# A change to a kernel

A Trainium2 kernel in Tile. Each change is traced through the code before it is run; then its result is given, and at the end why.

## The kernel

This version passes the check below. Parts that the changes do not touch are left out, as marked.

~~~python
import math
from contextlib import ExitStack, contextmanager
import concourse.bass as bass
import concourse.tile as tile
from concourse import mybir
from concourse.masks import make_identity
from concourse._compat import with_exitstack
FP = mybir.dt.float32
BF = mybir.dt.bfloat16
U32 = mybir.dt.uint32
AF = mybir.ActivationFunctionType
ALU = mybir.AluOpType
AX = mybir.AxisListType
ENGINES = (mybir.EngineType.PE, mybir.EngineType.Activation, mybir.EngineType.DVE, mybir.EngineType.Pool)
P = 128
QB = 512
# ... lines 17 to 19 left out
def in_order(tc):
    traced = tc.nc.cur_bb.bb.instructions
    start = len(traced)
    yield
    last = {}
    for i in traced[start:]:
        if i.engine not in ENGINES:
            continue
        if i.engine in last:
            tc.add_manual_dep(i, last[i.engine].name,
                              mybir.DependencyInfo(mybir.DependencyClass.NoSync, mybir.DependencyReason.DATA),
                              reason="in_order")
        last[i.engine] = i
class Later:
    def __init__(self):
        self.waiting = []
    def put(self, slots, work):
        self.waiting.append([slots, work])
    def slot(self):
# ... lines 39 to 42 left out
        for _, work in due:
            work()
    def finish(self):
        while self.waiting:
            self.slot()
def steps(stream, count):
    for _ in range(count):
        if next(stream, StopIteration) is StopIteration:
            return False
    return True
@with_exitstack
def two_layers(ctx: ExitStack, tc: tile.TileContext, x, Wa, Wx, ba, bx, Lam,
               Wq, bq, Wk, bk, Wv, bv, Wr, br, Wo, bo,
               Wq1, bq1, Wk1, bk1, Wv1, bv1, Wo1, bo1,
               W_r, W_k, W_v, mu_r, mu_k, out):
    nc = tc.nc
    PE, ACT, DVE, POOL, SP = nc.tensor, nc.scalar, nc.vector, nc.gpsimd, nc.sync
    B, T, D = x.shape
    assert D == 2 * P and T % 1024 == 0
    NT = T // P
    NQ = T // QB
# ... lines 64 to 72 stand in the diff
    c1 = ctx.enter_context(tc.tile_pool(name="c1", bufs=2))
# ... lines 74 to 97 stand in the diff
        for q in range(NQ):
            SP.dma_start(rows_of(both, 4 * q, 4), src[:, 4 * q:4 * q + 4, :])
        return both
    def rows_of(both, n, count):
        n0 = n % (NT // 2)
        return both[n // (NT // 2)][:, n0:n0 + count, :]
    x_next = load_x(0)
    ident = const.tile([P, P], FP, tag="ident", name="ident")
    make_identity(nc, ident)
    mean_w = const.tile([P, P], FP, tag="mean_w", name="mean_w")
    POOL.memset(mean_w, 1.0 / T)
    ident_b = const.tile([P, P], BF, tag="ident_b", name="ident_b")
    DVE.tensor_copy(ident_b, ident)
    cmask = const.tile([P, P], BF, tag="cmask", name="cmask")
    POOL.memset(cmask, 0.0)
    POOL.affine_select(out=cmask, in_=cmask, compare_op=ALU.is_ge, fill=MASKED, base=0,
# ... lines 114 to 121 stand in the diff
        ACT.dma_start(t, w.rearrange("(c p) f -> p c f", p=P))
        return t
    def load_row(v, name):
        t = const.tile([P, v.shape[0]], FP, tag=name, name=name)
# ... lines 126 to 151 stand in the diff
    wr, br_b = load_w(Wr, "wr"), load_row(br, "br_b")
# ... lines 153 to 159 stand in the diff
        POOL.memset(t, 0.0)
        for c in range(2):
            POOL.tensor_copy(t[:, c, :].rearrange("p (h s) -> p h s", s=32)[:, :, 0:DH1],
# ... lines 163 to 169 stand in the diff
        t = const.tile([P, 2, D], FP, tag=name, name=name)
        ps = bank().rearrange("p (c d) -> p c d", c=2)
        for c in range(2):
            for d in range(2):
                PE.transpose(ps[:, c, d * P:(d + 1) * P], n[:, d, c * P:(c + 1) * P], ident)
# ... lines 175 to 227 stand in the diff
                    PE.transpose(ps[:, i * P:(i + 1) * P], y[:, q * QB + i * P:q * QB + (i + 1) * P], ident)
# ... lines 229 to 249 stand in the diff
        top = sm.tile([P, 8], FP, tag="top", name=f"top_{b}")
        idx = sm.tile([P, 8], U32, tag="idx", name=f"idx_{b}")
        DVE.max(top, dist)
# ... lines 253 to 315 stand in the diff
            for c in range(2):
                for i in range(2):
# ... lines 318 to 347 stand in the diff
                self.pT = half_tile(f"pT_{self.name}").rearrange("p (n q) -> p n q", q=P)
            for i in range(2):
                tr = bank()
                for n in range(4):
                    PE.transpose(tr[:, n * P:(n + 1) * P], self.p[j][:, i, n * P:(n + 1) * P], ident)
                n0 = 8 * i + 4 * j
                (DVE.tensor_copy if i == 0 else ACT.copy)(self.pT[:, n0:n0 + 4, :],
                                                          tr.rearrange("p (n q) -> p n q", q=P))
        def weigh(self):
            acc = bank()
            N = NT // 2
            for n in range(N):
                for i in range(2):
                    PE.matmul(acc[i * DH:(i + 1) * DH, 0:P], lhsT=self.v[i][:, n, self.k * DH:(self.k + 1) * DH],
                              rhs=self.pT[:, 8 * i + n, :], start=(n == 0), stop=(n == N - 1))
            self.o = c1.tile([P, P], FP, tag="o", name=f"o_{self.name}")
            ACT.copy(self.o, acc[:, 0:P])
            self.rc = sm.tile([P, 1], FP, tag="rc", name=f"rc_{self.name}")
            DVE.tensor_reduce(self.rc, self.sums, AX.X, ALU.add)
            DVE.reciprocal(self.rc, self.rc)
        def project(self):
            ps = bank()
# ... lines 370 to 398 stand in the diff
                second.weigh()
# ... lines 400 to 412 stand in the diff
        for q in range(NQ):
            blk = slice(q * QB, (q + 1) * QB)
            for w, bias, dst in ((wq1, bq1_c, qT), (wk1, bk1_c, kT)):
                ps = own_bank()
                for c in range(2):
                    PE.matmul(ps, lhsT=w[:, c, g * P:(g + 1) * P], rhs=xT[c][:, blk],
                              start=(c == 0), stop=(c == 1))
# ... lines 420 to 427 stand in the diff
                t = 2 * n + i
# ... lines 429 to 439 stand in the diff
            self.own = kc == q
            self.n = (t + 1) * P if self.own else QB
            self.qs = slice(q * QB + t * P, q * QB + (t + 1) * P)
            self.ks = slice(kc * QB, kc * QB + self.n)
            self.qT, self.kT, self.mx, self.s = qT, kT, mx[:, t, :, kc:kc + 1], [None] * 4
        def scores(self, h):
            self.s[h] = own_bank()
            PE.matmul(self.s[h][:, 0:self.n], lhsT=self.qT[strip(h), self.qs], rhs=self.kT[strip(h), self.ks],
                      start=True, stop=not self.own)
            if not self.own:
                self.reduce(h)
        def mask(self):
            for h in range(4):
                PE.matmul(self.s[h][:, self.n - P:self.n], lhsT=ident_b, rhs=cmask, start=False, stop=True)
            for h in range(4):
                self.reduce(h)
        def reduce(self, h):
            DVE.tensor_reduce(self.mx[:, h, :], self.s[h][:, 0:self.n], AX.X, ALU.max)
    class Weights:
        def __init__(self, q, t, g, qT, kT, vs, acc):
# ... lines 460 to 466 stand in the diff
            c0 = self.c0
            if self.p[h // 2] is None:
                self.p[h // 2] = pex.tile([P, 2, QB], FP, tag="p", name=f"p1_{h // 2}")
            p, s = self.p[h // 2], own_bank()
            PE.matmul(s[:, c0:QB], lhsT=self.kT[strip(h), self.ks],
                      rhs=self.qT[strip(h), self.q0 + c0:self.q0 + QB], start=True, stop=True)
            ACT.activation(p[:, h % 2, c0:QB], s[:, c0:QB], AF.Exp, scale=SC1)
            if self.own and h % 2 == 1:
                POOL.affine_select(out=p[:, :, c0:c0 + P], in_=p[:, :, c0:c0 + P], compare_op=ALU.is_ge,
                                   fill=0.0, base=0, pattern=[[0, 2], [1, P]], channel_multiplier=-1)
        def weigh(self, lo, hi):
# ... lines 478 to 494 stand in the diff
                for q in range(NQ):
                    mx = sm.tile([P, 4, 4, q + 1], FP, tag="mx1", name=f"mx1_{b}_{g}_{q}",
                                 padded_shape=[P, 4, 4, NQ])
                    for t in range(4):
                        for kc in range(q + 1):
                            yield Maxima(q, t, kc, *qk[g], mx)
                            if q == NQ - 1 and g + 1 < NG and (t * (q + 1) + kc) % 2 == 1:
                                later.put(1, lambda p=projecting[g + 1]: steps(p, 1))
                    turn_maxima(g, q, mx)
        def turn_maxima(g, q, mx):
            nm, qT = nms[q % 2], qk[g][0]
            DVE.tensor_reduce(nm.rearrange("p t (h s) -> p t h s", s=32)[:, :, :, DH1:DH1 + 1], mx,
                              AX.X, ALU.max, negate=True)
            def rest():
                ps = own_bank()
                for t in range(4):
                    PE.transpose(ps[:, t * P:(t + 1) * P], nm[:, t, :], ident)
                blk = slice(q * QB, (q + 1) * QB)
                DVE.tensor_tensor(qT[:, blk], ps, qT[:, blk], ALU.add)
            later.put(1, rest)
        def attending():
            for g in range(NG):
                for q in range(NQ):
                    for t in range(4 * q + 4):
                        yield g, q, Weights(q, t, g, *qk[g], vs, acc)
        def divide(g, q):
            o = c2_tile(f"o1_{b}_{g}_{q}")
            ACT.copy(o, acc)
            def rest():
                tp = own_bank()
                for t in range(4):
                    PE.transpose(tp[:, t * P:(t + 1) * P], o[:, t * P:(t + 1) * P], ident)
                tp = tp.rearrange("p (t h s) -> p t h s", h=4, s=32)
                rc = sm.tile([P, 4, 4, 1], FP, tag="rc1", name=f"rc1_{b}_{g}_{q}")
                DVE.reciprocal(rc, tp[:, :, :, DH1:DH1 + 1])
                to = rows_of(vals, 4 * q, 4)[:, :, g * 64:(g + 1) * 64]
# ... lines 531 to 538 stand in the diff
            g, q, unit = before
            if unit.last:
                divide(g, q)
        ms = maxima()
        valuing = values1(b, xT, vs)
        for _ in range(4 * NQ + 2):
            m = next(ms)
            for h in range(4):
                m.scores(h)
            if m.own:
                m.mask()
# ... lines 550 to 556 stand in the diff
                    for h in range(4):
                        m.scores(h)
                    m.mask()
                groups = ((), (2, 0, 3, 1))
            else:
                groups = ((2, 3), (0, 1))
            for half_, heads in enumerate(groups):
                for h in heads:
                    w.scores(h)
                    if m is not None and not m.own:
                        m.scores((h + 2) % 4)
                if before is not None:
                    lo, hi = (half_, half_ + 1) if not before[2].first else (0, 2 * half_)
                    before[2].weigh(lo * QB // 2, hi * QB // 2)
                    if half_ == 1:
# ... lines 572 to 585 stand in the diff
            m = c4_tile(f"{n}_{b}_{q}")
            lo = 1 if q == 0 else 0
            for c in range(2):
                if lo:
                    POOL.memset(m[:, c, 0:1], 0.0)
                DVE.tensor_scalar(m[:, c, lo:QB], xT[c][:, q * QB - 1 + lo:(q + 1) * QB - 1],
                                  om[:, c:c + 1], None, ALU.mult)
                DVE.scalar_tensor_tensor(m[:, c, :], xT[c][:, q * QB:(q + 1) * QB], mu[:, c:c + 1],
                                         m[:, c, :], ALU.mult, ALU.add)
            mixed.append(m)
            yield
        xr, xk = mixed
        ka = c4_tile(f"ka_{b}_{q}")
        for d in range(2):
            ps = own_bank()
            for c in range(2):
                PE.matmul(ps, lhsT=w_kT[:, c, d * P:(d + 1) * P], rhs=xk[:, c, :], start=(c == 0), stop=(c == 1))
            ACT.activation(ka[:, d, :], ps, AF.Relu)
            POOL.tensor_tensor(ka[:, d, :], ka[:, d, :], ka[:, d, :], ALU.mult)
            yield
        av = c4_tile(f"av_{b}_{q}")
        for c in range(2):
# ... lines 608 to 614 stand in the diff
            for i in range(2):
                t = 2 * u + i
                ts_ = slice(t * P, (t + 1) * P)
                o = slice(i * D, (i + 1) * D)
                for c in range(2):
                    PE.matmul(rr[:, o], lhsT=xr[:, c, ts_], rhs=w_rT[:, c, :], start=(c == 0), stop=(c == 1))
                for c in range(2):
                    PE.matmul(ar[:, o], lhsT=av[:, c, ts_], rhs=wo1[:, c, :], start=(c == 0), stop=(c == 1))
# ... lines 623 to 630 stand in the diff
            DVE.tensor_tensor(xs, ar, xs, ALU.add)
# ... lines 632 to 655 stand in the diff
        'L1_attn_W_q', 'L1_attn_b_q', 'L1_attn_W_k', 'L1_attn_b_k', 'L1_attn_W_v', 'L1_attn_b_v',
        'L1_attn_W_o', 'L1_attn_b_o',
        'L1_ffn_W_r', 'L1_ffn_W_k', 'L1_ffn_W_v', 'L1_ffn_mu_r', 'L1_ffn_mu_k']
def kernel(**inputs):
    import numpy as _np
    import concourse.bacc as _bacc
    import concourse.tile as _tile
    from concourse import mybir as _mybir
    from concourse.bass_utils import run_bass_kernel_spmd as _run
    nc = _bacc.Bacc("TRN2", target_bir_lowering=False, num_devices=1)
    arrays, args = {}, []
    for name in _INS:
        a = _np.ascontiguousarray(inputs[name])
        arrays[f"in_{name}_dram"] = a
        args.append(nc.dram_tensor(f"in_{name}_dram", a.shape, _mybir.dt.from_np(a.dtype), kind="ExternalInput").ap())
    shape = inputs['L0_attn_x'].shape
    args.append(nc.dram_tensor("out_0_dram", shape, _mybir.dt.float32, kind="ExternalOutput").ap())
# ... lines 673 to 676 left out
~~~

## The check

Each version is built for the chip and then run in the instruction-level simulator with its race detector on. The run must end, and the outputs must be finite and agree with the reference within bounds. A version can fail by a data race, a semaphore race, a deadlock, NaN or inf, wrong values, a read of memory that it has not written, or a refusal by the build. The simulator fills memory that was never written with NaN and refuses most reads of bytes that still belong to an earlier tile. Tile gives a tile its slot at its first write; tiles of one tag take their slots in the order in which the code first writes them, while other ready work may be reordered; a deadlock over slots is found when the kernel is built. The race detector takes semaphore waits and drains, with what follows from them, as order. Queue order serves between TensorE's matmuls and transposes, except in the row-tile case below; on another engine it does not order a compute instruction's write after an earlier compute instruction's read, whatever the distance. It also counts as data races, when nothing orders them, two engines on one PSUM bank and 32-partition quadrant, reads included; two matmuls from different row tiles of one tiling mode into one bank and quadrant; and two Pool instructions in which different Q7 cores both read or both write the same 16 partitions, the cores being counted from each operand's start partition. A wait on an engine's compute instruction covers its earlier compute instructions. Most reads of SBUF or PSUM bytes last written under another tensor's name are refused, padding included.

## Change 1, to the kernel above

~~~diff
--- before.py
+++ after.py
@@ -64,9 +64,10 @@
     NH, NA, DH = 16, 4, 64
     NG, DH1 = 4, 16
     SC0 = 1.0 / math.sqrt(DH)
+    LN8 = math.log(8.0)
     SC1 = 1.0 / math.sqrt(DH1)
     const = ctx.enter_context(tc.tile_pool(name="const", bufs=1))
-    half = ctx.enter_context(tc.tile_pool(name="half", bufs=14))
+    half = ctx.enter_context(tc.tile_pool(name="half", bufs=15))
     pex = ctx.enter_context(tc.tile_pool(name="pex", bufs=4))
     c4 = ctx.enter_context(tc.tile_pool(name="c4", bufs=4))
     c2 = ctx.enter_context(tc.tile_pool(name="c2", bufs=2))
@@ -74,24 +75,20 @@
     hw = ctx.enter_context(tc.tile_pool(name="hw", bufs=NA))
     sm = ctx.enter_context(tc.tile_pool(name="sm", bufs=2))
     psum = ctx.enter_context(tc.tile_pool(name="psum", bufs=1, space=bass.MemoryType.PSUM))
-    pairs = [psum.tile([P, 2, QB], FP, tag=f"ps{i}", name=f"ps{i}") for i in range(4)]
-    banks = [pairs[i // 2][:, i % 2, :] for i in range(8)]
+    banks = [psum.tile([P, QB], FP, tag=f"bank{i}", name=f"bank{i}") for i in range(8)]
     def half_tile(name):
         return half.tile([P, T], FP, tag="half", name=name)
     def c4_tile(name):
         return c4.tile([P, 2, QB], FP, tag="c4", name=name)
     def c2_tile(name):
         return c2.tile([P, QB], FP, tag="c2", name=name)
-    turn = {"pair": 0, "bank": 0, "own": 0}
-    def score_pair():
-        turn["pair"] = (turn["pair"] + 1) % 2
-        return pairs[turn["pair"]]
+    turn = {"high": 0, "seven": 0}
     def bank():
-        turn["bank"] = (turn["bank"] + 1) % 4
-        return banks[4 + turn["bank"]]
+        turn["high"] = (turn["high"] + 1) % 4
+        return banks[4 + turn["high"]]
     def own_bank():
-        turn["own"] = (turn["own"] + 1) % 7
-        return banks[turn["own"]]
+        turn["seven"] = (turn["seven"] + 1) % 7
+        return banks[turn["seven"]]
     def load_x(b):
         src = x[b].rearrange("(n p) d -> p n d", p=P)
         both = [half_tile(f"x_{b}_{i}").rearrange("p (n d) -> p n d", d=D) for i in range(2)]
@@ -114,8 +111,12 @@
                        pattern=[[-1, P]], channel_multiplier=1)
     eps_c = const.tile([P, 1], FP, tag="eps", name="eps_c")
     POOL.memset(eps_c, EPS)
-    one_c = const.tile([P, 1], FP, tag="one", name="one_c")
-    POOL.memset(one_c, 1.0)
+    quarter_c = const.tile([P, 1], FP, tag="quarter", name="quarter_c")
+    POOL.memset(quarter_c, 0.25)
+    heads_row = const.tile([P, NH], FP, tag="heads_row", name="heads_row")
+    POOL.iota(heads_row, pattern=[[1, NH]], base=0, channel_multiplier=0,
+              allow_small_or_imprecise_dtypes=True)
+    DVE.memset(banks[7], 0.0)
     def load_w(w, name, pool=None, tag=None):
         cols = w.shape[1]
         t = (pool or const).tile([P, 2, cols], FP, tag=tag or name, name=name)
@@ -126,26 +127,37 @@
         ACT.dma_start(t, v.partition_broadcast(P))
         return t
     wa, wx = load_w(Wa, "wa"), load_w(Wx, "wx")
-    rows = c4.tile([14, P], FP, tag="c4", name="rows")
+    rows = c4.tile([18, P], FP, tag="c4", name="rows")
     POOL.memset(rows, 0.0)
-    for i, v in enumerate((ba, bx, Lam, mu_r, mu_k)):
+    for i, v in enumerate((ba, bx, Lam, mu_r, mu_k, bo, bv1)):
         ACT.dma_start(rows[2 * i:2 * i + 2, :], v.rearrange("(c p) -> c p", p=P))
-    ACT.dma_start(rows[10:14, :].rearrange("g (j s) -> g j s", s=32)[:, :, 0:DH1],
+    ACT.dma_start(rows[14:18, :].rearrange("g (j s) -> g j s", s=32)[:, :, 0:DH1],
                   bq1.rearrange("(g j d) -> g j d", j=4, d=DH1))
     rowk = c4.tile([NG, P], FP, tag="c4", name="rowk")
     POOL.memset(rowk, 0.0)
     POOL.memset(rowk.rearrange("g (j s) -> g j s", s=32)[:, :, DH1:DH1 + 1], 1.0)
     ACT.dma_start(rowk.rearrange("g (j s) -> g j s", s=32)[:, :, 0:DH1],
                   bk1.rearrange("(g j d) -> g j d", j=4, d=DH1))
-    cols = const.tile([P, 18], FP, tag="cols", name="cols")
+    rowb = c4.tile([3 * NH, P], FP, tag="c4", name="rowb")
+    for i, v in enumerate((bq, bk, bv)):
+        for j in range(2):
+            ACT.dma_start(rowb[i * NH:(i + 1) * NH, j * DH:(j + 1) * DH], v.rearrange("(h d) -> h d", d=DH))
+    cols = const.tile([P, 22 + 3 * NH], FP, tag="cols", name="cols")
     pv = bank()
-    PE.transpose(pv[:, 0:14], rows, ident[:14, :14])
-    PE.transpose(pv[:, 14:18], rowk, ident[:NG, :NG])
-    DVE.tensor_copy(cols, pv[:, 0:18])
-    ba_c, bx_c, mu_rc, mu_kc = cols[:, 0:2], cols[:, 2:4], cols[:, 6:8], cols[:, 8:10]
-    bq1_c, bk1_c = cols[:, 10:14], cols[:, 14:18]
+    PE.transpose(pv[:, 0:18], rows, ident[:18, :18])
+    PE.transpose(pv[:, 18:22], rowk, ident[:NG, :NG])
+    PE.transpose(pv[:, 22:22 + 3 * NH], rowb, ident[:3 * NH, :3 * NH])
+    DVE.tensor_copy(cols, pv[:, 0:22 + 3 * NH])
+    mu_rc, mu_kc, bo_c, bv1_c = cols[:, 6:8], cols[:, 8:10], cols[:, 10:12], cols[:, 12:14]
+    bq1_c, bk1_c = cols[:, 14:18], cols[:, 18:22]
+    head_biases = cols[:, 22:22 + 3 * NH].rearrange("p (v h) -> p v h", h=NH)
+    half_b = const.tile([P, 4], FP, tag="half_b", name="half_b")
+    DVE.tensor_scalar(half_b, cols[:, 0:4], 0.5, None, ALU.mult)
+    ba_c, bx_c = half_b[:, 0:2], half_b[:, 2:4]
     a_c = const.tile([P, 2], FP, tag="a_c", name="a_c")
     ACT.activation(a_c, cols[:, 4:6], AF.Sigmoid)
+    ACT.activation(a_c, a_c, AF.Ln)
+    DVE.tensor_scalar(a_c, a_c, -0.5 * LN8, None, ALU.add)
     omm = const.tile([P, 4], FP, tag="omm", name="omm")
     DVE.tensor_scalar(omm, cols[:, 6:10], -1.0, 1.0, ALU.mult, ALU.add)
     omm_r, omm_k = omm[:, 0:2], omm[:, 2:4]
@@ -153,7 +165,6 @@
     wo2 = const.tile([P, NA, D], FP, tag="wo2", name="wo2")
     for i in range(2):
         ACT.dma_start(wo2[i * DH:(i + 1) * DH, :, :], Wo.rearrange("(k d) e -> d k e", d=DH))
-    bo_b = load_row(bo, "bo_b")
     def padded(w, name):
         n = load_w(w, name + "_n", c4, "c4")
         t = const.tile([P, 2, NG * P], FP, tag=name, name=name)
@@ -163,7 +174,7 @@
                              n[:, c, :].rearrange("p (h d) -> p h d", d=DH1))
         return t
     wq1, wk1 = padded(Wq1, "wq1"), padded(Wk1, "wk1")
-    wv1, bv1_b = load_w(Wv1, "wv1"), load_row(bv1, "bv1_b")
+    wv1 = load_w(Wv1, "wv1")
     wo1, bo1_b = load_w(Wo1, "wo1"), load_row(bo1, "bo1_b")
     def transposed(w, name):
         n = load_w(w, name + "_n", c4, "c4")
@@ -175,53 +186,65 @@
         DVE.tensor_copy(t, ps)
         return t
     w_rT, w_kT, w_vT = transposed(W_r, "w_rT"), transposed(W_k, "w_kT"), transposed(W_v, "w_vT")
+    DVE.tensor_scalar(w_vT, w_vT, 0.5, None, ALU.mult)
     nms = []
     for i in range(2):
         nm = const.tile([P, 4, P], FP, tag=f"nm{i}", name=f"nm{i}")
         POOL.memset(nm, 0.0)
         nms.append(nm)
-    def normed_T(xt, name):
-        st = sm.tile([P, NT, 6], FP, tag="st", name=f"st_{name}")
-        mv = sm.tile([P, NT, 2], FP, tag="mv", name=f"mv_{name}")
-        for t in range(NT):
-            DVE.bn_stats(st[:, t, :], rows_of(xt, t, 1)[:, 0, :])
-            DVE.bn_aggr(mv[:, t, :], st[:, t, :])
-        rs = sm.tile([P, NT], FP, tag="rs", name=f"rs_{name}")
-        ACT.activation(rs, mv[:, :, 1:2].rearrange("p n o -> p (n o)"), AF.Sqrt, bias=eps_c)
-        DVE.reciprocal(rs, rs)
-        xT = [half_tile(f"xT_{name}_{c}") for c in range(2)]
-        for q in range(NQ):
-            xn = c4_tile(f"xn_{name}_{q}").rearrange("p a (b d) -> p (a b) d", d=D)
+    class Norm:
+        def __init__(self, xt, name, bank):
+            self.xt, self.name, self.bank = xt, name, bank
+            self.st = sm.tile([P, NT, 6], FP, tag="st", name=f"st_{name}")
+            self.mv = sm.tile([P, NT, 2], FP, tag="mv", name=f"mv_{name}")
+            self.rs = sm.tile([P, NT], FP, tag="rs", name=f"rs_{name}")
+            self.xT = [half_tile(f"xT_{name}_{c}") for c in range(2)]
+        def stats(self, t):
+            DVE.bn_stats(self.st[:, t, :], rows_of(self.xt, t, 1)[:, 0, :])
+            DVE.bn_aggr(self.mv[:, t, :], self.st[:, t, :])
+        def root(self, t, n):
+            ACT.activation(self.rs[:, t:t + n], self.mv[:, t:t + n, 1:2].rearrange("p n o -> p (n o)"),
+                           AF.Sqrt, bias=eps_c)
+        def inverse(self, t, n):
+            DVE.reciprocal(self.rs[:, t:t + n], self.rs[:, t:t + n])
+        def rows(self, q, i0, i1):
+            if i0 == 0:
+                self.xn = c4_tile(f"xn_{self.name}_{q}").rearrange("p a (b d) -> p (a b) d", d=D)
+            for i in range(i0, i1):
+                t = 4 * q + i
+                DVE.tensor_scalar(self.xn[:, i, :], rows_of(self.xt, t, 1)[:, 0, :], self.mv[:, t, 0:1],
+                                  self.rs[:, t:t + 1], ALU.subtract, ALU.mult)
+        def turn(self, q, c, copy):
+            ps = self.bank()
             for i in range(4):
-                t = 4 * q + i
-                DVE.tensor_scalar(xn[:, i, :], rows_of(xt, t, 1)[:, 0, :], mv[:, t, 0:1], rs[:, t:t + 1],
-                                  ALU.subtract, ALU.mult)
-            for c in range(2):
-                ps = bank()
-                for i in range(4):
-                    PE.transpose(ps[:, i * P:(i + 1) * P], xn[:, i, c * P:(c + 1) * P], ident)
-                (ACT.copy if c == 0 else DVE.tensor_copy)(xT[c][:, q * QB:(q + 1) * QB], ps)
-        return xT
-    def recurrence(b, xT, xt):
+                PE.transpose(ps[:, i * P:(i + 1) * P], self.xn[:, i, c * P:(c + 1) * P], ident)
+            copy(self.xT[c][:, q * QB:(q + 1) * QB], ps)
+    def recurrence(b, xT, xt, added):
+        hs = []
         for h in range(2):
             at, bt, y = (half_tile(f"{n}_{b}_{h}") for n in ("at", "bt", "y"))
+            hs.append((at, bt, y))
             for w, bias, dst in ((wa, ba_c, at), (wx, bx_c, bt)):
                 for q in range(NQ):
                     ps = bank()
                     for c in range(2):
                         PE.matmul(ps, lhsT=w[:, c, h * P:(h + 1) * P], rhs=xT[c][:, q * QB:(q + 1) * QB],
                                   start=(c == 0), stop=(c == 1))
-                    ACT.activation(dst[:, q * QB:(q + 1) * QB], ps, AF.Sigmoid, bias=bias[:, h:h + 1])
+                    ACT.activation(dst[:, q * QB:(q + 1) * QB], ps, AF.Tanh, bias=bias[:, h:h + 1], scale=0.5)
                     yield
-            ACT.activation(at, at, AF.Exp, scale=-math.log(8.0))
-            DVE.tensor_scalar(at, at, a_c[:, h:h + 1], None, ALU.mult)
-            POOL.tensor_tensor(bt, bt, xT[h], ALU.mult)
-            POOL.tensor_tensor(y, at, at, ALU.mult)
-            ACT.activation(y, y, AF.Sqrt, bias=one_c, scale=-1.0)
-            POOL.tensor_tensor(bt, bt, y, ALU.mult)
-            yield
+            ACT.activation(at, at, AF.Exp, scale=-0.5 * LN8, bias=a_c[:, h:h + 1])
+            DVE.scalar_tensor_tensor(bt, bt, 1.0, xT[h], ALU.add, ALU.mult)
+            ACT.activation(y, at, AF.Square)
+            yield
+        for at, bt, y in hs:
+            ACT.activation(y, y, AF.Sqrt, bias=quarter_c, scale=-0.25)
+        yield
+        for h, (at, bt, y) in enumerate(hs):
+            DVE.tensor_tensor(bt, bt, y, ALU.mult)
             DVE.tensor_tensor_scan(y, at, bt, 0.0, ALU.mult, ALU.add)
-            yield
+            DVE.tensor_scalar(y, y, added[:, h:h + 1], None, ALU.add)
+            yield
+        for h, (at, bt, y) in enumerate(hs):
             for q in range(NQ):
                 ps = bank()
                 for i in range(4):
@@ -229,21 +252,27 @@
                 xs = rows_of(xt, 4 * q, 4)[:, :, h * P:(h + 1) * P]
                 DVE.tensor_tensor(xs, ps.rearrange("p (n d) -> p n d", d=P), xs, ALU.add)
                 yield
-    def choose(b, xT):
+    class Chosen:
+        pass
+    def choose(b, xT, ch):
         s = sm.tile([P, 2], FP, tag="xsum", name=f"xsum_{b}")
         for c in range(2):
             DVE.tensor_reduce(s[:, c:c + 1], xT[c], AX.X, ALU.add)
-        ws = sm.tile([P, 2, NH], FP, tag="ws", name=f"ws_{b}")
-        ps = bank()
+            yield
+        ws = sm.tile([P, 2, NH], FP, tag="ws", name=f"ws_{b}", bufs=1)
         for c in range(2):
             DVE.tensor_scalar(ws[:, c, :], wr[:, c, :], s[:, c:c + 1], None, ALU.mult)
+        yield
+        ps = own_bank()
         for c in range(2):
             PE.matmul(ps[:, 0:NH], lhsT=mean_w, rhs=ws[:, c, :], start=(c == 0), stop=(c == 1))
         dist = sm.tile([P, NH], FP, tag="dist", name=f"dist_{b}")
         DVE.tensor_tensor(dist, ps[:, 0:NH], br_b, ALU.add)
         m = sm.tile([P, 4], FP, tag="gm", name=f"gm_{b}")
         DVE.tensor_reduce(m[:, 0:1], dist, AX.X, ALU.max, negate=True)
+        yield
         ACT.activation(dist, dist, AF.Exp, bias=m[:, 0:1])
+        yield
         DVE.tensor_reduce(m[:, 1:2], dist, AX.X, ALU.add)
         DVE.reciprocal(m[:, 1:2], m[:, 1:2])
         DVE.tensor_scalar(dist, dist, m[:, 1:2], None, ALU.mult)
@@ -253,63 +282,78 @@
         DVE.max_index(idx, top, dist)
         g = sm.tile([P, 5], FP, tag="g", name=f"g_{b}")
         DVE.tensor_scalar(m[:, 2:3], top[:, 0:1], -1.0, None, ALU.mult)
+        yield
         ACT.activation(g[:, 0:NA], top[:, 0:NA], AF.Exp, bias=m[:, 2:3])
         ACT.activation(g[:, 4:5], m[:, 2:3], AF.Exp)
+        wq_v, wk_v, wv_v = (w.rearrange("(c p) f -> p c f", p=P) for w in (Wq, Wk, Wv))
+        ch.wv = hw.tile([P, 2, NA * DH], FP, tag="wv", name=f"wv_{b}", bufs=1)
+        ch.wq, ch.wk = [], []
+        for k in range(NA):
+            h = nc.values_load(idx[0:1, k:k + 1], engines=[mybir.EngineType.SP],
+                               min_val=0, max_val=NH - 1)
+            sel = bass.ds(h * DH, DH)
+            wq_ = hw.tile([P, 2, DH], FP, tag="wq", name=f"wq_{b}_{k}")
+            wk_ = hw.tile([P, 2, DH], FP, tag="wk", name=f"wk_{b}_{k}")
+            SP.dma_start(wq_, wq_v[:, :, sel])
+            SP.dma_start(wk_, wk_v[:, :, sel])
+            SP.dma_start(ch.wv[:, :, k * DH:(k + 1) * DH], wv_v[:, :, sel])
+            ch.wq.append(wq_)
+            ch.wk.append(wk_)
+        yield
         DVE.tensor_reduce(m[:, 3:4], g[:, 0:NA], AX.X, ALU.add)
         DVE.tensor_scalar(g[:, 4:5], g[:, 4:5], float(NH - NA), m[:, 3:4], ALU.mult, ALU.add)
         DVE.reciprocal(g[:, 4:5], g[:, 4:5])
         DVE.tensor_scalar(g[:, 0:NA], g[:, 0:NA], g[:, 4:5], None, ALU.mult)
-        heads = []
-        wq_v, wk_v, wv_v = (w.rearrange("(c p) f -> p c f", p=P) for w in (Wq, Wk, Wv))
-        wv_ = hw.tile([P, 2, NA * DH], FP, tag="wv", name=f"wv_{b}", bufs=1)
-        bv_ = hw.tile([P, NA * DH], FP, tag="bv", name=f"bv_{b}", bufs=1)
+        at = sm.tile([P, NA], FP, tag="at_", name=f"at_{b}")
+        DVE.tensor_copy(at, idx[:, 0:NA])
+        hot = sm.tile([P, NA, NH], FP, tag="hot", name=f"hot_{b}", bufs=1)
+        DVE.tensor_tensor(hot, at.unsqueeze(2).to_broadcast([P, NA, NH]),
+                          heads_row.unsqueeze(1).to_broadcast([P, NA, NH]), ALU.is_equal)
+        ch.bias = sm.tile([P, 3, NA], FP, tag="bias", name=f"bias_{b}")
+        yield
+        for i in range(3):
+            pick = sm.tile([P, NA, NH], FP, tag="pick", name=f"pick_{b}_{i}", bufs=1)
+            DVE.tensor_tensor(pick, hot, head_biases[:, i, :].unsqueeze(1).to_broadcast([P, NA, NH]), ALU.mult)
+            DVE.tensor_reduce(ch.bias[:, i, :], pick, AX.X, ALU.add)
+            DVE.tensor_tensor(ch.bias[:, i, :], ch.bias[:, i, :], g[:, 0:NA], ALU.mult)
+        DVE.tensor_scalar(ch.bias[:, 0, :], ch.bias[:, 0, :], SC0, None, ALU.mult)
+        yield
+        ps = own_bank()
+        for c in range(2):
+            for k in range(NA):
+                PE.matmul(ps[:, c:c + 1], lhsT=wo2[0:DH, k, c * P:(c + 1) * P], rhs=ch.bias[0:DH, 2, k:k + 1],
+                          start=(k == 0), stop=(k == NA - 1))
+        ch.added = sm.tile([P, 2], FP, tag="added", name=f"added_{b}")
+        DVE.tensor_tensor(ch.added, ps[:, 0:2], bo_c, ALU.add)
+        yield
         for k in range(NA):
-            h = nc.values_load(idx[0:1, k:k + 1], engines=[mybir.EngineType.SP],
-                               min_val=0, max_val=NH - 1)
-            sel = bass.ds(h * DH, DH)
-            own = slice(k * DH, (k + 1) * DH)
-            wq_ = hw.tile([P, 2, P], FP, tag="wq", name=f"wq_{b}_{k}")
-            wk_ = hw.tile([P, 2, DH], FP, tag="wk", name=f"wk_{b}_{k}")
-            bqk = hw.tile([P, 2], FP, tag="bqk", name=f"bqk_{b}_{k}")
-            for i in range(2):
-                half_ = slice(i * DH, (i + 1) * DH)
-                SP.dma_start(wq_[:, :, half_], wq_v[:, :, sel])
-                SP.dma_start(bqk[half_, 0:1], bq[sel].rearrange("(d o) -> d o", o=1))
-                SP.dma_start(bqk[half_, 1:2], bk[sel].rearrange("(d o) -> d o", o=1))
-            SP.dma_start(wk_, wk_v[:, :, sel])
-            SP.dma_start(wv_[:, :, own], wv_v[:, :, sel])
-            SP.dma_start(bv_[:, own], bv[sel].partition_broadcast(P))
-            gk = g[:, k:k + 1]
+            gk, wq_, wk_, own = g[:, k:k + 1], ch.wq[k], ch.wk[k], slice(k * DH, (k + 1) * DH)
             DVE.tensor_scalar(wq_, wq_, gk, SC0, ALU.mult, ALU.mult)
-            DVE.tensor_scalar(bqk[:, 0:1], bqk[:, 0:1], gk, SC0, ALU.mult, ALU.mult)
-            DVE.tensor_scalar(bqk[:, 1:2], bqk[:, 1:2], gk, None, ALU.mult)
             DVE.tensor_scalar(wk_, wk_, gk, None, ALU.mult)
-            DVE.tensor_scalar(wv_[:, :, own], wv_[:, :, own], gk, None, ALU.mult)
-            DVE.tensor_scalar(bv_[:, own], bv_[:, own], gk, None, ALU.mult)
-            heads.append((wq_, wk_, bqk))
-        return heads, wv_, bv_
+            DVE.tensor_scalar(ch.wv[:, :, own], ch.wv[:, :, own], gk, None, ALU.mult)
+            yield
     HT = T // 2
     NJ = HT // QB
-    def values0(b, xT, wv_, bv_):
-        v = [half_tile(f"v0_{b}_{i}").rearrange("p (n f) -> p n f", f=NA * DH) for i in range(2)]
+    def values0(b, xT, wv_, v):
         for n in range(NT // 2):
-            ps = bank().rearrange("p (n d) -> p n d", n=2)
+            ps = bank()
             for i in range(2):
                 t = 2 * n + i
                 for c in range(2):
-                    PE.matmul(ps[:, i, :], lhsT=xT[c][:, t * P:(t + 1) * P], rhs=wv_[:, c, :],
+                    PE.matmul(ps[:, i * D:(i + 1) * D], lhsT=xT[c][:, t * P:(t + 1) * P], rhs=wv_[:, c, :],
                               start=(c == 0), stop=(c == 1))
-            DVE.tensor_tensor(rows_of(v, 2 * n, 2), ps,
-                              bv_.unsqueeze(1).to_broadcast([P, 2, NA * DH]), ALU.add)
-        return v
-    def project0(b, k, xT, head, qT, kT):
-        wq_, wk_, bqk = head
+            (DVE.tensor_copy if n % 2 else ACT.copy)(rows_of(v, 2 * n, 2), ps.rearrange("p (n d) -> p n d", d=D))
+            yield
+    def project0(b, k, xT, ch, qT, kT):
+        wq_, wk_ = ch.wq[k], ch.wk[k]
         for q in range(NQ):
             blk = slice(q * QB, (q + 1) * QB)
             ps = bank()
             for c in range(2):
-                PE.matmul(ps, lhsT=wq_[:, c, :], rhs=xT[c][:, blk], start=(c == 0), stop=(c == 1))
-            ACT.activation(qT[:, blk], ps, AF.Identity, bias=bqk[:, 0:1])
+                for i in range(2):
+                    PE.matmul(ps[i * DH:(i + 1) * DH, :], lhsT=wq_[:, c, :], rhs=xT[c][:, blk],
+                              start=(c == 0), stop=(c == 1))
+            ACT.activation(qT[:, blk], ps, AF.Identity, bias=ch.bias[:, 0, k:k + 1])
             yield
         for j in range(NJ):
             ps = bank()
@@ -318,30 +362,32 @@
                     k0 = i * HT + j * QB
                     PE.matmul(ps[i * DH:(i + 1) * DH, :], lhsT=wk_[:, c, :], rhs=xT[c][:, k0:k0 + QB],
                               start=(c == 0), stop=(c == 1))
-            ACT.activation(kT[:, j * QB:(j + 1) * QB], ps, AF.Identity, bias=bqk[:, 1:2])
+            ACT.activation(kT[:, j * QB:(j + 1) * QB], ps, AF.Identity, bias=ch.bias[:, 1, k:k + 1])
             yield
     class Tile0:
         def __init__(self, b, k, t, qT, kT, v, xt):
             self.name = f"{b}_{k}_{t}"
             self.k, self.t, self.qT, self.kT, self.v, self.xt = k, t, qT, kT, v, xt
-            self.s, self.p = [], []
+            self.p = []
         def scores(self, j):
-            s = score_pair()
-            self.s.append(s)
             if j == 0:
-                self.mx = sm.tile([P, NJ], FP, tag="mx0", name=f"mx0_{self.name}")
+                self.mx = sm.tile([P, 2 * NJ], FP, tag="mx0", name=f"mx0_{self.name}")
             for i in range(2):
                 half_ = slice(i * DH, (i + 1) * DH)
-                PE.matmul(s[:, i, :], lhsT=self.qT[half_, self.t * P:(self.t + 1) * P],
+                PE.matmul(banks[2 * j + i], lhsT=self.qT[half_, self.t * P:(self.t + 1) * P],
                           rhs=self.kT[half_, j * QB:(j + 1) * QB], start=True, stop=True)
-            DVE.tensor_reduce(self.mx[:, j:j + 1], s, AX.XY, ALU.max)
+            for i in range(2):
+                n = 2 * j + i
+                DVE.tensor_reduce(self.mx[:, n:n + 1], banks[n], AX.X, ALU.max)
         def exponentials(self):
             nm = sm.tile([P, 1], FP, tag="nm0", name=f"nm0_{self.name}")
             DVE.tensor_reduce(nm, self.mx, AX.X, ALU.max, negate=True)
-            self.sums = sm.tile([P, NJ], FP, tag="sums", name=f"sums_{self.name}", bufs=4)
+            self.sums = sm.tile([P, 2 * NJ], FP, tag="sums", name=f"sums_{self.name}", bufs=4)
             for j in range(NJ):
                 p = pex.tile([P, 2, QB], FP, tag="p", name=f"p0_{self.name}_{j}")
-                ACT.activation(p, self.s[j], AF.Exp, bias=nm, accum_out=self.sums[:, j:j + 1])
+                for i in range(2):
+                    n = 2 * j + i
+                    ACT.activation(p[:, i, :], banks[n], AF.Exp, bias=nm, accum_out=self.sums[:, n:n + 1])
                 self.p.append(p)
         def turn(self, j):
             if j == 0:
@@ -370,29 +416,54 @@
             PE.matmul(ps[:, 0:D], lhsT=self.o, rhs=wo2[:, self.k, :], start=True, stop=True)
             xs = rows_of(self.xt, self.t, 1)[:, 0, :]
             DVE.scalar_tensor_tensor(xs, ps[:, 0:D], self.rc, xs, ALU.mult, ALU.add)
-    def attention0(b, xT, xt, chosen, recurring):
-        heads, wv_, bv_ = chosen
-        def projected(k):
-            qT = half_tile(f"q0_{b}_{k}")
-            kT = c4.tile([P, HT], FP, tag="k0", name=f"k0_{b}_{k}", bufs=2)
-            return (qT, kT), project0(b, k, xT, heads[k], qT, kT)
-        qk, projecting = projected(0)
-        steps(projecting, 100)
-        v = values0(b, xT, wv_, bv_)
+    def attention0(b, xT, xt, ch, recurring, first, v):
+        qk, following = first, None
+        background = recurring
         tiles = [None] * 3
+        norm = Norm(xt, f"1_{b}", bank)
+        norming = iter(())
+        def all_blocks():
+            for q in range(NQ):
+                norm.root(4 * q, 4)
+                yield
+                norm.inverse(4 * q, 4)
+                norm.rows(q, 0, 2)
+                yield
+                yield
+                norm.rows(q, 2, 4)
+                yield
+                for c in range(2):
+                    norm.turn(q, c, ACT.copy)
+                    yield
+                    yield
         for n in range(NA * NT + 3):
             k, t = divmod(n, NT)
             if t == 0 and 0 < k < NA:
                 steps(projecting, 100)
-                qk = qk_next
+                qk = following
             new = Tile0(b, k, t, *qk, v, xt) if k < NA else None
             last, second, third = tiles
+            if t == NT - 6 and k + 1 < NA:
+                following = half_tile(f"q0_{b}_{k + 1}"), c4.tile([P, HT], FP, tag="k0", name=f"k0_{b}_{k + 1}", bufs=2)
+                projecting = project0(b, k + 1, xT, ch, *following)
             if new:
                 new.scores(0)
                 new.scores(1)
+                if t >= NT - 6 and k + 1 < NA:
+                    steps(projecting, 1)
+                elif n >= (NA - 1) * NT + 7:
+                    if n == (NA - 1) * NT + 7:
+                        norming = all_blocks()
+                    steps(norming, 1)
                 new.exponentials()
+            else:
+                steps(norming, 1)
             if third:
                 third.project()
+                if n - 3 >= (NA - 1) * NT:
+                    norm.stats(n - 3 - (NA - 1) * NT)
+            steps(norming, 1)
+            steps(background, 1)
             if last:
                 last.turn(0)
             if second:
@@ -400,13 +471,10 @@
             if last:
                 last.turn(1)
             tiles = [new, last, second]
-            if k == 0:
-                steps(recurring, 2)
-            if t == NT - 8 and k + 1 < NA:
-                qk_next, projecting = projected(k + 1)
-            if t >= NT - 8 and k + 1 < NA:
-                steps(projecting, 1)
-        steps(recurring, 100)
+        steps(background, 100)
+        steps(norming, 100)
+        return norm.xT
+    VT = 6
     def strip(h):
         return slice(32 * h, 32 * h + 32)
     def project1(b, g, xT, qT, kT):
@@ -420,8 +488,8 @@
                 ACT.activation(dst[:, blk], ps, AF.Identity, bias=bias[:, g:g + 1])
                 yield
     def values1(b, xT, vs):
-        for i in range(NQ):
-            POOL.memset(vs[i][:, :, :, DH1:32], 1.0)
+        for v in vs:
+            POOL.memset(v[:, :, :, DH1:DH1 + 1], 1.0)
         for n in range(NT // 2):
             ps = own_bank()
             for i in range(2):
@@ -429,11 +497,8 @@
                 for c in range(2):
                     PE.matmul(ps[:, i * D:(i + 1) * D], lhsT=xT[c][:, t * P:(t + 1) * P],
                               rhs=wv1[:, c, :], start=(c == 0), stop=(c == 1))
-            n0 = 2 * n % 4
-            DVE.tensor_tensor(vs[n // 2][:, n0:n0 + 2, :, 0:DH1],
-                              ps.rearrange("p (n h d) -> p n h d", n=2, d=DH1),
-                              bv1_b.rearrange("p (h d) -> p h d", d=DH1).unsqueeze(1)
-                              .to_broadcast([P, 2, 4 * NG, DH1]), ALU.add)
+            n0 = 2 * n % VT
+            ACT.copy(vs[2 * n // VT][:, n0:n0 + 2, :, 0:DH1], ps.rearrange("p (n h d) -> p n h d", n=2, d=DH1))
             yield
     class Maxima:
         def __init__(self, q, t, kc, qT, kT, mx):
@@ -460,7 +525,7 @@
             self.own, self.c0 = t >= 4 * q, max(t - 4 * q, 0) * P
             self.first, self.last = t == 0, t == 4 * q + 3
             self.ks, self.q0 = slice(t * P, (t + 1) * P), q * QB
-            self.v = [vs[t // 4][:, t % 4, 4 * g + h, :] for h in range(4)]
+            self.v = [vs[t // VT][:, t % VT, 4 * g + h, :] for h in range(4)]
             self.qT, self.kT, self.acc = qT, kT, acc
             self.p = [None, None]
         def scores(self, h):
@@ -478,17 +543,18 @@
             lo = max(lo, self.c0)
             if lo < hi:
                 for h in range(4):
-                    PE.matmul(self.acc[strip(h), lo:hi], lhsT=self.v[h], rhs=self.p[h // 2][:, h % 2, lo:hi],
+                    PE.matmul(self.acc[32 * h:32 * h + DH1 + 1, lo:hi], lhsT=self.v[h], rhs=self.p[h // 2][:, h % 2, lo:hi],
                               start=self.first, stop=self.last)
-    def layer1(b, xT, x1):
-        vs = [half_tile(f"v1_{b}_{i}").rearrange("p (n h s) -> p n h s", h=4 * NG, s=32) for i in range(NQ)]
+    def layer1(b, xT, x1, prepare):
+        vs = [half_tile(f"v1_{b}_{i}")[:, 0:VT * 4 * NG * (DH1 + 1)]
+              .rearrange("p (n h s) -> p n h s", h=4 * NG, s=DH1 + 1) for i in range(3)]
         vals = [half_tile(f"vals1_{b}_{i}").rearrange("p (n d) -> p n d", d=D) for i in range(2)]
         qk = [[half_tile(f"{n}1_{b}_{g}") for n in "qk"] for g in range(NG)]
         projecting = [project1(b, g, xT, *qk[g]) for g in range(NG)]
         acc = banks[7]
         later = Later()
         mixing = []
-        x_next = [None]
+        preparing = iter(())
         def maxima():
             for g in range(NG):
                 steps(projecting[g], 2 * NQ)
@@ -531,8 +597,6 @@
                 DVE.tensor_tensor(to.rearrange("p t (h d) -> p t h d", d=DH1), tp[:, :, :, 0:DH1],
                                   rc.to_broadcast([P, 4, 4, DH1]), ALU.mult)
                 if g == NG - 1:
-                    if q == 0 and b + 1 < B:
-                        x_next[0] = load_x(b + 1)
                     mixing.append(channel_mix(b, q, xT, x1, vals))
             later.put(2, rest)
         def finish_block(before):
@@ -550,7 +614,7 @@
             steps(valuing, 1)
             later.slot()
         before = None
-        for g, q, w in attending():
+        for n, (g, q, w) in enumerate(attending()):
             m = next(ms, None)
             if m is None or m.own:
                 if m is not None:
@@ -572,14 +636,24 @@
                         finish_block(before)
                 later.slot()
             before = (g, q, w)
+            if g == 1 and n % 40 < NT:
+                xs = rows_of(x1, n % 40, 1)[:, 0, :]
+                POOL.tensor_tensor(xs, xs, bo1_b, ALU.add)
             if mixing and not steps(mixing[0], 1):
                 mixing.pop(0)
+            if g == NG - 1:
+                if q == 0 and w.first:
+                    preparing = prepare()
+                elif q > 0:
+                    steps(preparing, 1 if m is not None else 2)
         before[2].weigh(0, QB)
         finish_block(before)
         later.finish()
-        while mixing:
-            steps(mixing.pop(0), 1000)
-        return x_next[0]
+        steps(preparing, 100)
+        def rest():
+            for mix in mixing:
+                yield from mix
+        return rest()
     def channel_mix(b, q, xT, x1, vals):
         mixed = []
         for n, mu, om in (("xr", mu_rc, omm_r), ("xk", mu_kc, omm_k)):
@@ -608,7 +682,7 @@
             ps = own_bank()
             for i in range(4):
                 PE.transpose(ps[:, i * P:(i + 1) * P], rows_of(vals, 4 * q + i, 1)[:, 0, c * P:(c + 1) * P], ident)
-            (ACT.copy if c == 0 else DVE.tensor_copy)(av[:, c, :], ps)
+            ACT.activation(av[:, c, :], ps, AF.Identity, bias=bv1_c[:, c:c + 1])
             yield
         for u in range(2):
             ar, rr, kv = own_bank(), own_bank(), own_bank()
@@ -623,8 +697,8 @@
                 for c in range(2):
                     PE.matmul(kv[:, o], lhsT=ka[:, c, ts_], rhs=w_vT[:, c, :], start=(c == 0), stop=(c == 1))
             sg = c2_tile(f"sg_{b}_{q}_{u}")
-            ACT.activation(sg, rr, AF.Sigmoid)
-            DVE.tensor_tensor(sg, kv, sg, ALU.mult)
+            ACT.activation(sg, rr, AF.Tanh, scale=0.5)
+            DVE.scalar_tensor_tensor(sg, sg, 1.0, kv, ALU.add, ALU.mult)
             n0 = 4 * q + 2 * u
             xo = rows_of(x1, n0, 2)
             xs = xo.rearrange("p n d -> p (n d)")
@@ -632,24 +706,53 @@
             POOL.tensor_tensor(xs, xs, sg, ALU.add)
             SP.dma_start(out[b].rearrange("(n p) d -> p n d", p=P)[:, n0:n0 + 2, :], xo)
             yield
-    for b in range(B):
-        xt = x_next
-        xT = normed_T(xt, f"0_{b}")
-        heads = choose(b, xT)
-        recurring = recurrence(b, xT, xt)
-        steps(recurring, 8)
-        for n in range(NT):
-            xs = rows_of(xt, n, 1)[:, 0, :]
-            POOL.tensor_tensor(xs, xs, bo_b, ALU.add)
-        with in_order(tc):
-            attention0(b, xT, xt, heads, recurring)
-        x1 = xt
-        xT = normed_T(x1, f"1_{b}")
-        for n in range(NT):
-            xs = rows_of(x1, n, 1)[:, 0, :]
-            POOL.tensor_tensor(xs, xs, bo1_b, ALU.add)
-        with in_order(tc):
-            x_next = layer1(b, xT, x1)
+    def prepared(b, ready):
+        xt = load_x(b)
+        norm = Norm(xt, f"0_{b}", own_bank)
+        ch = Chosen()
+        ready.append((xt, norm.xT, ch))
+        def go():
+            for t in range(0, NT, 2):
+                norm.stats(t)
+                norm.stats(t + 1)
+                yield
+            norm.root(0, NT)
+            yield
+            norm.inverse(0, NT)
+            for q in range(NQ):
+                norm.rows(q, 0, 2)
+                yield
+                norm.rows(q, 2, 4)
+                yield
+                for c in range(2):
+                    norm.turn(q, c, DVE.tensor_copy)
+                    yield
+            yield from choose(b, norm.xT, ch)
+        return go()
+    with in_order(tc):
+        ready = []
+        steps(prepared(0, ready), 100)
+        mixing = iter(())
+        for b in range(B):
+            xt, xT, ch = ready.pop()
+            recurring = recurrence(b, xT, xt, ch.added)
+            for _ in range(8):
+                steps(recurring, 1)
+                steps(mixing, 1)
+            steps(mixing, 100)
+            v = [half_tile(f"v0_{b}_{i}").rearrange("p (n f) -> p n f", f=NA * DH) for i in range(2)]
+            q0, k0 = half_tile(f"q0_{b}_0"), c4.tile([P, HT], FP, tag="k0", name=f"k0_{b}_0", bufs=2)
+            valuing, projecting = values0(b, xT, ch.wv, v), project0(b, 0, xT, ch, q0, k0)
+            for i in range(10):
+                steps(recurring, 1)
+                steps(valuing, 1)
+                if i >= 4:
+                    steps(projecting, 1)
+            steps(recurring, 2)
+            x1 = xt
+            xT = attention0(b, xT, xt, ch, recurring, (q0, k0), v)
+            mixing = layer1(b, xT, x1, lambda: prepared(b + 1, ready) if b + 1 < B else iter(()))
+        steps(mixing, 100)
 _INS = ['L0_attn_x', 'L0_attn_Wa', 'L0_attn_Wx', 'L0_attn_ba', 'L0_attn_bx', 'L0_attn_Lam',
         'L0_ffn_Wq', 'L0_ffn_bq', 'L0_ffn_Wk', 'L0_ffn_bk', 'L0_ffn_Wv', 'L0_ffn_bv',
         'L0_ffn_Wr', 'L0_ffn_br', 'L0_ffn_Wo', 'L0_ffn_bo',
~~~

### Trace

1. The hunks, in order.
- Head: `LN8` is added, and `half` goes from 14 to 15 slots.
- PSUM: four pairs become eight one-bank tiles. `bank()` rotates banks 4-7, `own_bank()` rotates 0-6.
- Constants: `quarter_c`, `heads_row`, a memset of `banks[7]`, `rows` and `cols` widened to 18 and 70, and a new `rowb` of 48 rows. `a_c` becomes a log. `bo_b` and `bv1_b` go.
- `w_vT` is halved. `Norm` replaces `normed_T`.
- `recurrence` uses Tanh and takes `added`. `choose` becomes a generator with one-hot biases.
- `values0`, `project0`, `Tile0` and `attention0` are reworked.
- Layer 1: `vs` is packed 17 wide in 3 tiles, the bias moves to `av`, and the next batch is prepared inside.
- The main loop lies wholly in `in_order`.

2. Shapes. `vs` has 3 tiles of `VT = 6` row tiles. With D = 256 this covers NT = 16, so T = 2048, NQ = 4, NJ = 2. One half tile is 8192 B, and 6·16·17 = 1632 elements fit in 2048. `n0 = 2 * n % VT` gives 0, 2, 4, 0, so no pair straddles tiles.

3. Space, in bytes per partition.
- `half` 15·8192 = 122880; `pex` 16384; `c4` 16384 plus k0 8192; `c2` 4096; `c1` 1024; `hw` 2048·3 = 6144. Subtotal 175104.
- `const`: masks and identities 1536; eps, quarter, heads_row 128; wa, wx 4096; cols 288 and three small 96; wr, br 192; wo2 4096; wq1, wk1 8192; wv1, wo1 4096; bo1_b 1024; three transposes 6144; nm 4096. Sum 33984.
- `sm`: st 768, mv 256, rs 128, mx1 512, hot 256, pick 256, the rest 1280: 3456.
- Total 212544 against about 212,800. It fits by a few hundred bytes, with 32-byte padding taken in.

4. Startup rows. `rows` holds ba 0-1, bx 2-3, Lam 4-5, mu_r 6-7, mu_k 8-9, bo 10-11, bv1 12-13, bq1 14-17. The slices of `cols` agree. `rowb` has no memset, but both j halves are DMA-written for all 48 rows, so the transpose reads only written bytes. The unchanged `x_next = load_x(0)` now loads two tiles nobody reads; they only free slots later.

5. Arithmetic. Sigmoid is (1+tanh(z/2))/2, and `half_b` halves the bias. The decay is exp(−0.5·LN8·t + ln a − 0.5·LN8), as before. `bt` carries a factor 2, and sqrt(0.25−0.25a²) carries one half. `(sg+1)*kv` with `w_vT` halved agrees. Softmax weights sum to one, so moving bv1 to `av` and the layer-0 value bias through `wo2[0:DH]` into `added` is exact. `added` joins y after the scan, so it does not recur.

6. Does acc hold unwritten rows? `self.acc[32 * h:32 * h + DH1 + 1, lo:hi]` writes 17 of 32 partitions, while `ACT.copy(o, acc)` reads all. `DVE.memset(banks[7], 0.0)` wrote every partition under that tile's name, and later `bank()` users leave finite values. The Trainium skill's PSUM page says `first_mm` clears bits, not data, and inactive partitions keep their data. The transposes carry the padding only to columns past DH1 that nothing reads. The first unit weighs 0:QB at once because half 0 gives (0, 0), so no second start clears a sum. Closed.

7. Does anything take bank 7 during layer 1? `prepared` gives `Norm` `own_bank`, and both `choose` allocations are `own_bank`. `bank()` resumes only after `later.finish()`, when the last copy of acc is issued. Closed.

8. Row tiles. `Tile0.scores` sends rows 0-63 to bank 2j and rows 64-127 to bank 2j+1, separate banks. `project0` stacks M = 64 outputs in different quadrants with K = 128. The added `choose` product uses row tile 0 only; its c = 1 start clears bits, while column 0's finished data stays.

9. Half slots under `in_order`, where, with all 15 slots held, a first write before the release that it needs in one engine's order would deadlock.
- Batch start: x 2, xT 2; after 8 steps at0, bt0. By i = 9: at, bt, y twice is 6, v 2, q 1: 13. The two following steps do the roots and scan 0; n = 0 does scan 1. The first pT comes at n = 1, with at and bt gone: about 10.
- End of attention: x 2, v 2, q 1 and new xT 2, plus a few pT; below 15.
- Layer 1: x1 2, xT 2, v 3, vals 2, qk 4 at a group change: 13. Maxima run 18 of 40 units ahead, so projection of g+2 starts when group g is done.
- At g = 3, q = 0, after `w.scores`: qk is 2, total 11; loading x makes 13, next xT makes 15. Exactly 15.
- Leftover mixing: x1, xT, vals, x, xT is at most 10; at0, bt0 make at most 12, and the leftover mix is over by the end of these 8 steps.
No cycle.

10. c4, 4 slots. Channel mix holds xr, xk, ka, then xr, ka, av; xk's last read, the second ka product, precedes av's write. One `xn` at a time adds one: 4. k0 has its own tag and two slots. `wv` has one slot, and the new DMA comes long after `values0` of the old batch.

11. Is norm 1 fed before stats exist? Norming starts at n = 55 with two steps a trip, and one block takes 8 steps, four trips. Root(0,4) at n = 55 needs t = 3, done at n = 54. Block 1 at n = 59 needs t = 7, done at 58. Block 2 at 63 needs 11, done at 62. Block 3 runs after the loop, when t = 15 is done at 66. The recurrence additions finish by n = 8 or so, before any stats.

12. Generator counts. `project0` yields 6, and t = 10..15 gives 6. `prepared` yields about 40; units with q > 0 give 18 + 36, and `steps(preparing, 100)` drains the rest. The lambda reads b within its own call. `ch.added` exists when `recurrence` is made, since preparation is complete.

13. The bo1 addition runs at g == 1, n%40 < 16, each row once, after norm 1 is complete and before any mixing at g = 3. Pool operands all start at partition 0, so each core keeps its own partitions. `values_load` reads idx after `max_index`; SP lies outside `ENGINES`, and its data dependence is tracked.

14. Weighing. No step found a fault. The riskiest points are the exact 15 half slots, closed by qk of group 2 having ended before `preparing = prepare()`, and the few hundred spare bytes. The read of acc's padding is closed by the memset of `banks[7]`. The forecast is a pass, with the remaining doubt on space and slots.

Verdict before the run: it passes the check (chance of passing: 77 in 100).

### Result

The version passed the check. It also gave the right result on a Trainium2 chip.

## Why change 1 passed

A near version read memory that it had not written, or went out of bounds:

~~~text
RuntimeError: Attempt to read data for sbuf tensor mv_1_0_583 (id: 87) accessed memory that's partially uninitialized
~~~

From that version to this one:

~~~diff
--- before.py
+++ after.py
@@ -452,6 +452,6 @@
                 if t >= NT - 6 and k + 1 < NA:
                     steps(projecting, 1)
-                elif n >= (NA - 1) * NT + 6:
-                    if n == (NA - 1) * NT + 6:
+                elif n >= (NA - 1) * NT + 7:
+                    if n == (NA - 1) * NT + 7:
                         norming = all_blocks()
                     steps(norming, 1)
~~~

The easiest place to break is the early start of the layer-1 norm, while `attention0` is still filling its statistics. `norm.stats(n - 3 - (NA - 1) * NT)` writes row tile n-51 of `mv`, after `third.project()` in the same trip. `norm.root(4 * q, 4)` reads four row tiles, and on the trip that starts norming it is issued before that write.

With NA = 4 and NT = 16, `n == (NA - 1) * NT + 7` is trip 55. Tile 3 was written on trip 54, so `root(0, 4)` finds tiles 0 to 3 written. A block takes 8 steps at two per trip, so block 1 starts at trip 59 and needs tile 7, written at 58. Block 2 starts at 63 and needs tile 11, written at 62. Block 3 runs in `steps(norming, 100)`, after trip 66 wrote tile 15.

The near version differs only in `+ 6`. There `root(0, 4)` is issued on trip 54, before `norm.stats(3)`. Its message names `mv_1_0_583` as partially uninitialized, the `mv` of `Norm(xt, f"1_{b}", bank)` for b = 0. The reading instruction is not named; `root` is the likely one. The rule, that unwritten bytes may as a rule not be read, comes from the check and the message; the trip order comes from the code.

The trace in hindsight. Step 11 decided it: it recounted trips 55, 59 and 63 against statistics finished at 54, 58 and 62, and put block 3 after the loop. Step 2 inferred NT = 16, since the shape of x is not printed; `n % 40 < NT` supports it, because 40 units per group mean NQ = 4. The pass settles the open doubts of step 14: the build accepted a total that step 3 put a few hundred bytes under the limit, and the 15 `half` slots of step 9 gave no deadlock. It also bears out step 6 on the padding of acc. Step 14 ranked those risks above the norm's start, although the near version shows that start had no trip to spare.

To carry over. When a consumer generator is started inside a pipelined loop that still produces its input, compute for each block the trip of its first read and the trip of the last write it needs, and compare their order within one trip.
